# A change to a kernel

A Trainium2 kernel in Tile for eight cores. Each change is traced through the code before it is run; then its result is given, and at the end why.

## The inputs

From the reference program:

~~~python
kernel_name = 'mk_xattn_ffn_d1_seqx_r8_48dec6'
~~~

The reference program's inputs, by name, type and shape, before any split over the cores:

~~~text
x: bfloat16 [64, 64, 128]
ctx_1024: bfloat16 [64, 64, 128]
L0_xattn_Wq: bfloat16 [128, 128]
L0_xattn_bq: bfloat16 [128]
L0_xattn_Wk: bfloat16 [128, 128]
L0_xattn_bk: bfloat16 [128]
L0_xattn_Wv: bfloat16 [128, 128]
L0_xattn_bv: bfloat16 [128]
L0_xattn_Wo: bfloat16 [128, 128]
L0_xattn_bo: bfloat16 [128]
L0_ffn_gate_w: bfloat16 [8, 128]
L0_ffn_w1: bfloat16 [8, 128, 448]
L0_ffn_w2: bfloat16 [8, 448, 128]
L0_ffn_w3: bfloat16 [8, 128, 448]
~~~

## The kernel

This version passes the check below.

~~~python
import ml_dtypes
import numpy as np
import concourse.bass as bass
import concourse.tile as tile
from concourse import mybir
from concourse.libnrt import (
    PhysicalAddress,
    get_dma_mask_from_physical,
    logical_to_physical_core_id,
)
BF = mybir.dt.bfloat16
F32 = mybir.dt.float32
ALU = mybir.AluOpType
ACTF = mybir.ActivationFunctionType
AX = mybir.AxisListType
ENG = mybir.EngineType
NP = 4
EPS = 1e-5
CAP = 20
SCALE = float(1.0 / np.sqrt(8.0))
def input_shard_spec():
    eight = ("core_a", "core_b", "hbm")
    return {"x": (eight, None, None), "ctx_1024": (eight, None, None)}
def _constants():
    i = np.arange(128)
    ident = np.eye(128, dtype=np.float32)
    tri = ((i[:, None] // 64 == i[None, :] // 64) & (i[:, None] <= i[None, :])).astype(np.float32)
    kmask = np.repeat((i[:, None] // 8) % 8 == np.arange(8)[None, :], 64, axis=1).astype(np.float32)
    slot = np.arange(40)
    mine = slot[None, :] // CAP == i[:, None] // 64
    code = np.where(mine, slot[None, :] % CAP + 1, -1).astype(np.float32)
    codes = np.repeat(code[:, :, None], 8, axis=2).reshape(128, 320)
    first = np.concatenate([ident, -ident], axis=1).astype(ml_dtypes.bfloat16)
    third = np.concatenate([tri, codes], axis=1).astype(ml_dtypes.bfloat16)
    return first, kmask.astype(ml_dtypes.bfloat16), third
def kernel(tc, ins, outs):
    nc = tc.nc
    out = outs[0]
    V, S, G, T = nc.vector, nc.scalar, nc.gpsimd, nc.tensor
    first, second, third = _constants()
    c1_dram = nc.inline_tensor(first, name="consts_a")
    c2_dram = nc.inline_tensor(second, name="consts_b")
    c3_dram = nc.inline_tensor(third, name="consts_c")
    with (
        tc.sbuf_pool(name="keep", bufs=1) as keep,
        tc.sbuf_pool(name="work", bufs=2) as work,
        tc.psum_pool(name="psa", bufs=4) as psa,
        tc.psum_pool(name="psm", bufs=2) as psm,
        tc.psum_pool(name="psf", bufs=2) as psf,
    ):
        def bankA(shape, dt=F32):
            return psa.tile(shape, dt, tag="bankA", name="bankA")
        def bankM(shape, dt=F32):
            return psm.tile(shape, dt, tag="bankM", name="bankM")
        def bankF(shape, dt=F32):
            return psf.tile(shape, dt, tag="bankF", name="bankF")
        x_sb = keep.tile([128, NP, 128], BF, name="x_sb")
        c_sb = keep.tile([128, 2, 2, 128], BF, name="c_sb")
        c1 = keep.tile([128, 256], BF, name="c1")
        c2 = keep.tile([128, 512], BF, name="c2")
        c3 = keep.tile([128, 128 + 320], BF, name="c3")
        w_sb = keep.tile([128, 4, 128], BF, name="w_sb")
        bias = keep.tile([128, 3], BF, name="bias")
        bo = keep.tile([1, 128], BF, name="bo")
        gw = keep.tile([8, 128], BF, name="gw")
        w1 = keep.tile([128, 8, 512], BF, name="w1")
        w3 = keep.tile([128, 8, 512], BF, name="w3")
        w2 = keep.tile([128, 8, 4, 128], BF, name="w2")
        def tok(ap):
            return ap.rearrange("b s d -> (b s) d").rearrange("(p t) d -> t p d", t=128)
        def pairs(ap):
            return ap.rearrange("b s d -> (b s) d").rearrange("(h m y) d -> m h y d", m=128, y=2)
        xv, cv = tok(ins["x"]), pairs(ins["ctx_1024"])
        nc.sync.dma_start(out=c1[:], in_=c1_dram[:, :])
        nc.scalar.dma_start(out=c_sb[:], in_=cv)
        nc.sync.dma_start(out=x_sb[:, 0:2], in_=xv[:, 0:2])
        nc.scalar.dma_start(out=w_sb[:, 1, :], in_=ins["L0_xattn_Wk"][:, :])
        nc.sync.dma_start(out=bias[:, 1:2], in_=ins["L0_xattn_bk"][:].unsqueeze(1))
        nc.scalar.dma_start(out=w_sb[:, 0, :], in_=ins["L0_xattn_Wq"][:, :])
        nc.sync.dma_start(out=bias[:, 0:1], in_=ins["L0_xattn_bq"][:].unsqueeze(1))
        nc.sync.dma_start(out=c2[:], in_=c2_dram[:, :])
        nc.sync.dma_start(out=x_sb[:, 2:4], in_=xv[:, 2:4])
        nc.sync.dma_start(out=w_sb[:, 2, :], in_=ins["L0_xattn_Wv"][:, :])
        nc.sync.dma_start(out=w_sb[:, 3, :], in_=ins["L0_xattn_Wo"][:, :])
        nc.sync.dma_start(out=c3[:], in_=c3_dram[:, :])
        nc.gpsimd.dma_start(out=bias[:, 2:3], in_=ins["L0_xattn_bv"][:].unsqueeze(1))
        nc.gpsimd.dma_start(out=bo[:], in_=ins["L0_xattn_bo"][:].unsqueeze(0))
        nc.gpsimd.dma_start(out=gw[:], in_=ins["L0_ffn_gate_w"][:, :])
        for h in range(2):
            e = slice(4 * h, 4 * h + 4)
            nc.sync.dma_start(out=w1[:, e, 0:448], in_=ins["L0_ffn_w1"][e].rearrange("e d f -> d e f"))
            nc.sync.dma_start(out=w3[:, e, 0:448], in_=ins["L0_ffn_w3"][e].rearrange("e d f -> d e f"))
            for q in range(4):
                nc.sync.dma_start(
                    out=w2[:, 4 * h + q, 0:3],
                    in_=ins["L0_ffn_w2"][4 * h + q, 0:384].rearrange("(c p) d -> p c d", p=128),
                )
            nc.sync.dma_start(
                out=w2[0:64, e, 3], in_=ins["L0_ffn_w2"][e, 384:448].rearrange("e p d -> p e d")
            )
        S.preload_act_table_set("natural_log_exp_and_others")
        ident = c1[:, 0:128]
        nident = c1[:, 128:256]
        kmask = c2[:].rearrange("p (j k) -> p j k", j=8)
        tri = c3[:, 0:128]
        codes = c3[:, 128:448].rearrange("p (c e) -> p c e", e=8)
        warm = keep.tile([128, 512], BF, name="warm")
        eps = keep.tile([128, 1], F32, name="eps")
        vbd = keep.tile([128, 8, 8, 2, 9], BF, name="vbd")
        ones = keep.tile([1, 128], BF, name="ones")
        comb = keep.tile([128, NP, 8, 64], BF, name="comb")
        gbuf = [keep.tile([128, 4, 2, 64], BF, name=f"gbuf{k}") for k in range(3)]
        wT = keep.tile([128, 4, 128], BF, name="wT")
        cT = keep.tile([128, NP, 128], BF, name="cT")
        kT = keep.tile([128, NP, 128], BF, name="kT")
        kx = keep.tile([128, 8, 8, 64], BF, name="kx")
        qT = keep.tile([128, NP, 128], BF, name="qT")
        xT = keep.tile([128, NP, 128], BF, name="xT")
        xn = keep.tile([128, NP, 128], BF, name="xn")
        cb = keep.tile([1, 128], BF, name="cb")
        gT = keep.tile([128, 8], BF, name="gT")
        wqT, wkT, wvT, woT = (wT[:, n, :] for n in range(4))
        st1 = keep.tile([128, NP, 6], F32, name="st1")
        mv1 = keep.tile([128, NP, 2], F32, name="mv1")
        rs1 = keep.tile([128, NP], F32, name="rs1")
        x1 = keep.tile([128, NP, 128], BF, name="x1")
        xn2 = keep.tile([128, NP, 128], BF, name="xn2")
        lg = keep.tile([128, NP, 8], F32, name="lg")
        top = keep.tile([128, NP, 8], F32, name="top")
        sel = keep.tile([128, NP, 8], BF, name="sel")
        posk = keep.tile([128, NP, 8], BF, name="posk")
        disp = keep.tile([128, NP, 40, 8], BF, name="disp")
        xd = keep.tile([128, 2, 8, 2, 40], BF, name="xd")
        dl = keep.tile([128, NP, 8], F32, name="dl")
        ex = keep.tile([128, NP, 8], F32, name="ex")
        sm = keep.tile([128, NP], F32, name="sm")
        rsm = keep.tile([128, NP], F32, name="rsm")
        pr = keep.tile([128, NP, 8], BF, name="pr")
        cbT = keep.tile([128, 2, 8, 128], BF, name="cbT")
        ob = keep.tile([128, NP, 128], BF, name="ob")
        gath = keep.tile([128, 2, 8, 2, 128], BF, name="gath")
        def fills():
            V.memset(warm[:], 0.0)
            V.memset(eps[:], EPS)
            V.memset(vbd[:], 0.0)
            for j2 in range(2):
                V.memset(vbd[64 * j2 : 64 * j2 + 64, :, :, j2, 8:9], 1.0)
            V.memset(ones[:], 1.0)
            G.memset(w1[:, :, 448:512], 0.0)
            G.memset(w3[:, :, 448:512], 0.0)
            G.memset(w2[64:128, :, 3], 0.0)
            for g in gbuf:
                G.memset(g[:], 0.0)
            G.memset(comb[:], 0.0)
        def keep_warm(n):
            pz = bankM([128, 512])
            for k in range(n):
                T.matmul(pz[:], warm[:, 0:128], warm[:])
        def load_w(n):
            pw = bankM([128, 128], BF)
            T.transpose(pw[:], w_sb[:, n, :], ident)
            S.copy(wT[:, n], pw[:])
        def load_ctx(h):
            pc = bankF([128, 2, 128], BF)
            for y in range(2):
                T.transpose(pc[:, y, :], c_sb[:, h, y, :], ident)
            V.tensor_copy(
                cT[:, 2 * h : 2 * h + 2].rearrange("d p (b y i) -> d (p b) y i", b=2, y=2),
                pc[:].rearrange("d y (b i) -> d b y i", b=4),
            )
        def keys(p0, p1):
            n = p1 - p0
            pk = bankA([128, n, 128])
            T.matmul(pk[:].rearrange("d p t -> d (p t)"), wkT, cT[:, p0:p1].rearrange("d p t -> d (p t)"))
            S.activation(kT[:, p0:p1], pk[:], ACTF.Identity, bias=bias[:, 1:2])
        def mask_keys(eng, p):
            return eng.tensor_tensor(
                kx[:, 2 * p : 2 * p + 2],
                kT[:, p].rearrange("d (b k) -> d b k", b=2).unsqueeze(2).broadcast_to([128, 2, 8, 64]),
                kmask.unsqueeze(1).broadcast_to([128, 2, 8, 64]),
                ALU.mult,
            )
        def stats1(p0, p1):
            for p in range(p0, p1):
                V.bn_stats(st1[:, p], x_sb[:, p, :])
                V.bn_aggr(mv1[:, p], st1[:, p])
            S.activation(rs1[:, p0:p1], mv1[:, p0:p1, 1], ACTF.Ln, bias=eps[:])
            S.activation(rs1[:, p0:p1], rs1[:, p0:p1], ACTF.Exp, scale=-0.5)
        def norm1(p):
            V.tensor_scalar(
                xn[:, p, :], x_sb[:, p, :], mv1[:, p, 0:1], rs1[:, p : p + 1], ALU.subtract, ALU.mult
            )
        def queries(p0, p1):
            n = p1 - p0
            px = bankF([128, n, 128], BF)
            for p in range(p0, p1):
                T.transpose(px[:, p - p0, :], xn[:, p, :], ident)
            S.copy(xT[:, p0:p1], px[:])
            pq = bankA([128, n, 128])
            T.matmul(pq[:].rearrange("d p t -> d (p t)"), wqT, xT[:, p0:p1].rearrange("d p t -> d (p t)"))
            S.activation(qT[:, p0:p1], pq[:], ACTF.Identity, bias=bias[:, 0:1])
        def values():
            pv = bankA([128, 8, 8, 8])
            for b in range(8):
                cols = cT[:].rearrange("d p t -> d (p t)")[:, 64 * b : 64 * b + 64]
                for j2 in range(2):
                    T.matmul(
                        pv[64 * j2 : 64 * j2 + 64, b],
                        cols,
                        wvT.rearrange("d (h j e) -> d h j e", j=2, e=8)[:, :, j2],
                    )
            for j2 in range(2):
                r = slice(64 * j2, 64 * j2 + 64)
                S.copy(vbd[r, :, :, j2, 0:8], pv[r])
        def out_bias():
            pcb = bankM([1, 128])
            T.matmul(pcb[:], bias[:, 2:3], woT)
            V.tensor_tensor(cb[:], pcb[:], bo[:], ALU.add)
            pg = bankM([128, 8], BF)
            T.transpose(pg[:], gw[:], ident[0:8, 0:8])
            V.tensor_copy(gT[:], pg[:])
        A = [dict() for p in range(NP)]
        def scores(p):
            a = A[p]
            a["sc"] = [bankA([128, 8, 64]) for r in range(2)]
            for b2 in range(2):
                for r in range(2):
                    rows = slice(64 * r, 64 * r + 64)
                    T.matmul(
                        a["sc"][r][64 * b2 : 64 * b2 + 64],
                        qT[rows, p, 64 * b2 : 64 * b2 + 64],
                        kx[rows, 2 * p + b2].rearrange("d j k -> d (j k)"),
                    )
            a["mx"] = work.tile([128, 2, 8], BF, name="mx", tag="mx")
            a["pT"] = work.tile([128, 2, 4, 2, 64], BF, name="pT", tag="pT")
        def maxes(p, r):
            V.tensor_reduce(A[p]["mx"][:, r], A[p]["sc"][r][:], AX.X, ALU.max)
        def scores_t(p):
            a = A[p]
            a["st"] = [bankA([128, 4, 2, 64]) for r in range(2)]
            for jp in range(4):
                for b2 in range(2):
                    for r in range(2):
                        rows = slice(64 * r, 64 * r + 64)
                        T.matmul(
                            a["st"][r][:, jp, b2],
                            kx[rows, 2 * p + b2, 2 * jp : 2 * jp + 2].rearrange("d j k -> d (j k)"),
                            qT[rows, p, 64 * b2 : 64 * b2 + 64],
                            start=jp == 0 and b2 == 0,
                            stop=False,
                        )
        def expo(p, r):
            a = A[p]
            for jp in range(4):
                for j2 in range(2):
                    h = 2 * jp + j2
                    T.matmul(
                        a["st"][r][64 * j2 : 64 * j2 + 64, jp],
                        a["mx"][:, r, h : h + 1].broadcast_to([128, 64]),
                        nident,
                        start=False,
                        stop=jp == 3,
                    )
            S.activation(a["pT"][:, r], a["st"][r][:], ACTF.Exp, scale=SCALE)
        def av(p, r):
            a = A[p]
            if r == 0:
                a["po"] = bankM([128, 8, 2, 9])
            for jp in range(4):
                for b2 in range(2):
                    T.matmul(
                        a["po"][64 * b2 : 64 * b2 + 64, 4 * r + jp],
                        a["pT"][:, r, jp, b2],
                        vbd[:, 2 * p + b2, 4 * r + jp].rearrange("k j d -> k (j d)"),
                    )
        def norm(p):
            a = A[p]
            rec = work.tile([128, 8, 2], F32, name="rec", tag="rec")
            V.reciprocal(rec[:], a["po"][:, :, :, 8])
            a["on"] = work.tile([128, 8, 2, 8], BF, name="on", tag="on")
            V.tensor_tensor(
                a["on"][:],
                a["po"][:, :, :, 0:8],
                rec[:].unsqueeze(3).broadcast_to([128, 8, 2, 8]),
                ALU.mult,
            )
        def turn_o(p):
            a = A[p]
            pot = bankM([128, 128], BF)
            T.transpose(pot[:], a["on"][:].rearrange("q h j d -> q (h j d)"), ident)
            a["oT"] = work.tile([128, 128], BF, name="oT", tag="oT")
            S.copy(a["oT"][:], pot[:])
        def project(p):
            a = A[p]
            a["py"] = bankF([128, 128])
            T.matmul(a["py"][:], ident, x_sb[:, p, :], start=True, stop=False)
            T.matmul(a["py"][:], ones[:], cb[:], start=False, stop=False)
            T.matmul(a["py"][:], a["oT"][:], woT, start=False, stop=True)
        def stats2(p):
            a = A[p]
            st2 = work.tile([128, 6], F32, name="ln_st", tag="ln_st")
            a["mv"] = work.tile([128, 2], F32, name="ln_mv", tag="ln_mv")
            V.bn_stats(st2[:], a["py"][:])
            V.bn_aggr(a["mv"][:], st2[:])
        def rstd2(p):
            a = A[p]
            a["rs"] = work.tile([128, 1], F32, name="ln_rs", tag="ln_rs")
            S.activation(a["rs"][:], a["mv"][:, 1:2], ACTF.Ln, bias=eps[:])
            S.activation(a["rs"][:], a["rs"][:], ACTF.Exp, scale=-0.5)
            S.copy(x1[:, p, :], a["py"][:])
        def norm2(p):
            a = A[p]
            nb = work.tile([128, 1], F32, name="ln_nb", tag="ln_nb")
            V.scalar_tensor_tensor(nb[:], a["mv"][:, 0:1], -1.0, a["rs"][:], ALU.mult, ALU.mult)
            S.activation(xn2[:, p, :], a["py"][:], ACTF.Identity, bias=nb[:], scale=a["rs"][:])
        def turn_x(p):
            a = A[p]
            pxt = bankF([128, 128], BF)
            T.transpose(pxt[:], xn2[:, p, :], ident)
            a["x2T"] = work.tile([128, 128], BF, name="x2T", tag="x2T")
            S.copy(a["x2T"][:], pxt[:])
        def logits(p):
            plg = bankF([128, 8])
            T.matmul(plg[:], A[p]["x2T"][:], gT[:])
            V.tensor_copy(lg[:, p], plg[:])
            V.max(top[:, p, :], lg[:, p, :])
        sh = [128, 2, 8]
        def select(h):
            hp = slice(2 * h, 2 * h + 2)
            V.tensor_tensor(sel[:, hp], lg[:, hp], top[:, hp, 1:2].broadcast_to(sh), ALU.is_ge)
            V.tensor_tensor(dl[:, hp], lg[:, hp], top[:, hp, 0:1].broadcast_to(sh), ALU.subtract)
            S.activation(ex[:, hp], dl[:, hp], ACTF.Exp)
            ppos = bankM([128, 2, 8])
            T.matmul(ppos[:], tri, sel[:, hp])
            V.tensor_tensor(posk[:, hp], ppos[:], sel[:, hp], ALU.mult)
        def dispatch(p):
            V.tensor_tensor(
                disp[:, p],
                posk[:, p].unsqueeze(1).broadcast_to([128, 40, 8]),
                codes,
                ALU.is_equal,
            )
            pd = bankA([128, 40, 8])
            T.matmul(pd[:], xn2[:, p, :], disp[:, p])
            S.copy(xd[:, p // 2, :, p % 2, :], pd[:].rearrange("d c e -> d e c"))
        def probs(h):
            hp = slice(2 * h, 2 * h + 2)
            V.tensor_reduce(sm[:, hp], ex[:, hp], AX.X, ALU.add)
            V.reciprocal(rsm[:, hp], sm[:, hp])
            V.tensor_tensor(pr[:, hp], ex[:, hp], rsm[:, hp].unsqueeze(2).broadcast_to(sh), ALU.mult)
            for p in (2 * h, 2 * h + 1):
                G.tensor_tensor(
                    comb[:, p, :, 0:40],
                    disp[:, p].rearrange("t c e -> t e c"),
                    pr[:, p].unsqueeze(2).broadcast_to([128, 8, 40]),
                    ALU.mult,
                )
        def combine_weights(h):
            pct = bankM([128, 8, 128], BF)
            for p2 in range(2):
                for e in range(8):
                    T.transpose(pct[64 * p2 : 64 * p2 + 64, e, :], comb[:, 2 * h + p2, e, :], ident)
            V.tensor_copy(cbT[:, h], pct[:])
        X = [dict() for k in range(16)]
        PF = [None, None]
        def residual(h):
            PF[h] = [bankF([128, 128]) for p2 in range(2)]
            for p2 in range(2):
                T.matmul(PF[h][p2][:], ident, x1[:, 2 * h + p2, :], start=True, stop=False)
        def hidden(k):
            h, e = divmod(k, 8)
            a = X[k]
            a["h1"] = bankA([128, 4, 80])
            a["h3"] = bankA([128, 4, 80])
            rhs = xd[:, h, e].rearrange("d p c -> d (p c)")
            for c in range(4):
                T.matmul(a["h1"][:, c, :], w1[:, e, 128 * c : 128 * c + 128], rhs)
            for c in range(4):
                T.matmul(a["h3"][:, c, :], w3[:, e, 128 * c : 128 * c + 128], rhs)
        def gate(k):
            a = X[k]
            sl = work.tile([128, 4, 80], BF, name="sl", tag="sl")
            S.activation(sl[:], a["h1"][:], ACTF.Silu)
            a["g"] = gbuf[k % 3]
            V.tensor_tensor(
                a["g"][:, :, :, 0:40],
                a["h3"][:].rearrange("f k (p c) -> f k p c", p=2),
                sl[:].rearrange("f k (p c) -> f k p c", p=2),
                ALU.mult,
            )
        def down(k):
            a, e = X[k], k % 8
            pe = bankM([128, 128])
            for c in range(4):
                T.matmul(
                    pe[:], a["g"][:, c].rearrange("f p c -> f (p c)"), w2[:, e, c, :],
                    start=c == 0, stop=c == 3,
                )
            a["eo"] = work.tile([128, 128], BF, name="eo", tag="eo")
            S.copy(a["eo"][:], pe[:])
        def combine(k):
            h, e = divmod(k, 8)
            for p2 in range(2):
                r = slice(64 * p2, 64 * p2 + 64)
                T.matmul(PF[h][p2][:], cbT[r, h, e, :], X[k]["eo"][r, :], start=False, stop=e == 7)
        def finish(h):
            S.copy(ob[:, 2 * h, :], PF[h][0][:])
            V.tensor_copy(ob[:, 2 * h + 1, :], PF[h][1][:])
        rows = out.rearrange("b s d -> (b s) d").rearrange("(r h p t) d -> t h r p d", r=8, h=2, t=128)
        def gather(cc, h):
            arr = cc.sems[h]
            hp = slice(2 * h, 2 * h + 2)
            for arm in tc.SwitchCoreId([ENG.Pool, ENG.SP], n=256):
                rank = arm.logical % 8
                if rank == 0:
                    nc.sync.dma_start(out=rows[:, h, 0], in_=ob[:, hp])
                    inc = 0
                    for r in range(1, 8):
                        src = logical_to_physical_core_id(
                            arm.logical % 128 + r, arm.node_id_4 & 1, trn_type="TRN2"
                        )
                        inc += get_dma_mask_from_physical(src, arm.pa.phys).bit_count()
                    if h == 0:
                        cc.wait_entry_barrier(synchronizes=[gath[:]])
                    cc.wait_inc(arr, inc, acquire=[gath[:, h]])
                    for p in range(2):
                        nc.sync.dma_start(out=rows[:, h, 1:8, p], in_=gath[:, h, 1:8, p])
                else:
                    root = logical_to_physical_core_id(
                        arm.logical % 128 - rank, arm.node_id_4 & 1, trn_type="TRN2"
                    )
                    to = PhysicalAddress.from_phys(root, node_id=arm.node_id_4)
                    cc.remote_dma(
                        gath[:, h, rank], ob[:, hp], remote_sem=arr, pid=to.pnc, routing_id=to.rid,
                        dma_engine_mask=get_dma_mask_from_physical(arm.pa.phys, root),
                    )
        fills()
        with tc.manual_schedule(engines={ENG.PE, ENG.Activation, ENG.DVE}):
            keep_warm(5)
            load_w(1)
            load_ctx(0)
            load_ctx(1)
            keys(0, 1)
            stats1(0, 1)
            load_w(0)
            keys(1, 2)
            norm1(0)
            queries(0, 1)
            mask_keys(V, 0)
            stats1(1, 2)
            norm1(1)
            scores(0)
            keys(2, 4)
            dve_keys = mask_keys(V, 1)
            queries(1, 2)
            scores_t(0)
            load_w(2)
            for p in (2, 3):
                i = mask_keys(G, p)
                tc.add_manual_dep(
                    i.ins,
                    dve_keys.ins.name,
                    mybir.DependencyInfo(mybir.DependencyClass.Sync, mybir.DependencyReason.DATA),
                    reason="shared port",
                )
            values()
            load_w(3)
            for i in range(NP):
                maxes(i, 0)
                expo(i, 0)
                if i > 0:
                    norm(i - 1)
                    turn_o(i - 1)
                else:
                    stats1(2, 4)
                maxes(i, 1)
                expo(i, 1)
                if i == 0:
                    norm1(2)
                    norm1(3)
                    out_bias()
                if i > 1:
                    norm2(i - 2)
                if i > 0:
                    project(i - 1)
                if i + 1 < NP:
                    scores(i + 1)
                av(i, 0)
                if i == 0:
                    queries(2, 4)
                if i > 0:
                    stats2(i - 1)
                    rstd2(i - 1)
                if i > 1:
                    turn_x(i - 2)
                if i + 1 < NP:
                    scores_t(i + 1)
                av(i, 1)
                if i > 1:
                    logits(i - 2)
            norm(3)
            turn_o(3)
            norm2(2)
            project(3)
            turn_x(2)
            stats2(3)
            rstd2(3)
            logits(2)
            norm2(3)
            select(0)
            turn_x(3)
            dispatch(0)
            dispatch(1)
            logits(3)
            probs(0)
            select(1)
        with tc.collective(replica_groups=[list(range(8))], shared_outs=[gath[:]], sems=2) as cc:
            with tc.manual_schedule(engines={ENG.PE, ENG.Activation, ENG.DVE}):
                residual(0)
                hidden(0)
                dispatch(2)
                dispatch(3)
                hidden(1)
                gate(0)
                probs(1)
                combine_weights(0)
                for k in range(16):
                    if k + 1 < 16:
                        gate(k + 1)
                    down(k)
                    if k + 2 < 16:
                        hidden(k + 2)
                    if k > 0:
                        combine(k - 1)
                    if k == 4:
                        combine_weights(1)
                    if k == 8:
                        finish(0)
                        residual(1)
                combine(15)
                finish(1)
            gather(cc, 0)
            gather(cc, 1)
~~~

## The check

Each version is built for the chip and then run in the instruction-level simulator with its race detector on. The run must end, and the outputs must be finite and agree with the reference within bounds. A version can fail by a data race, a semaphore race, a deadlock, NaN or inf, wrong values, a read of memory that it has not written, or a refusal by the build. The simulator fills memory that was never written with NaN and refuses most reads of bytes that still belong to an earlier tile. Tile gives a tile its slot at its first write; tiles of one tag take their slots in the order in which the code first writes them, while other ready work may be reordered; a deadlock over slots is found when the kernel is built.

## Change 1, to the kernel above

~~~diff
--- before.py
+++ after.py
@@ -25,39 +25,36 @@
     i = np.arange(128)
     ident = np.eye(128, dtype=np.float32)
     tri = ((i[:, None] // 64 == i[None, :] // 64) & (i[:, None] <= i[None, :])).astype(np.float32)
-    kmask = np.repeat((i[:, None] // 8) % 8 == np.arange(8)[None, :], 64, axis=1).astype(np.float32)
+    qmask = ((i[:, None] // 8) % 8 == np.arange(8)[None, :]).astype(np.float32)
     slot = np.arange(40)
     mine = slot[None, :] // CAP == i[:, None] // 64
     code = np.where(mine, slot[None, :] % CAP + 1, -1).astype(np.float32)
     codes = np.repeat(code[:, :, None], 8, axis=2).reshape(128, 320)
-    first = np.concatenate([ident, -ident], axis=1).astype(ml_dtypes.bfloat16)
+    first = np.concatenate([ident, -ident, qmask], axis=1).astype(ml_dtypes.bfloat16)
     third = np.concatenate([tri, codes], axis=1).astype(ml_dtypes.bfloat16)
-    return first, kmask.astype(ml_dtypes.bfloat16), third
+    return first, third
 def kernel(tc, ins, outs):
     nc = tc.nc
     out = outs[0]
     V, S, G, T = nc.vector, nc.scalar, nc.gpsimd, nc.tensor
-    first, second, third = _constants()
+    first, third = _constants()
     c1_dram = nc.inline_tensor(first, name="consts_a")
-    c2_dram = nc.inline_tensor(second, name="consts_b")
-    c3_dram = nc.inline_tensor(third, name="consts_c")
+    c3_dram = nc.inline_tensor(third, name="consts_b")
     with (
         tc.sbuf_pool(name="keep", bufs=1) as keep,
         tc.sbuf_pool(name="work", bufs=2) as work,
-        tc.psum_pool(name="psa", bufs=4) as psa,
-        tc.psum_pool(name="psm", bufs=2) as psm,
-        tc.psum_pool(name="psf", bufs=2) as psf,
+        tc.psum_pool(name="ps", bufs=1) as ps,
     ):
-        def bankA(shape, dt=F32):
-            return psa.tile(shape, dt, tag="bankA", name="bankA")
-        def bankM(shape, dt=F32):
-            return psm.tile(shape, dt, tag="bankM", name="bankM")
-        def bankF(shape, dt=F32):
-            return psf.tile(shape, dt, tag="bankF", name="bankF")
+        turn = {}
+        def bank(kind, shape, dt=F32):
+            ids = {"sc": (0, 1), "st": (2, 3, 4), "m": (5, 6)}.get(kind, (kind,))
+            n = turn.get(kind, 0)
+            turn[kind] = n + 1
+            k = ids[n % len(ids)]
+            return ps.tile(shape, dt, tag=f"bank{k}", name=f"bank{k}")
         x_sb = keep.tile([128, NP, 128], BF, name="x_sb")
         c_sb = keep.tile([128, 2, 2, 128], BF, name="c_sb")
-        c1 = keep.tile([128, 256], BF, name="c1")
-        c2 = keep.tile([128, 512], BF, name="c2")
+        c1 = keep.tile([128, 264], BF, name="c1")
         c3 = keep.tile([128, 128 + 320], BF, name="c3")
         w_sb = keep.tile([128, 4, 128], BF, name="w_sb")
         bias = keep.tile([128, 3], BF, name="bias")
@@ -73,14 +70,14 @@
         xv, cv = tok(ins["x"]), pairs(ins["ctx_1024"])
         nc.sync.dma_start(out=c1[:], in_=c1_dram[:, :])
         nc.scalar.dma_start(out=c_sb[:], in_=cv)
-        nc.sync.dma_start(out=x_sb[:, 0:2], in_=xv[:, 0:2])
-        nc.scalar.dma_start(out=w_sb[:, 1, :], in_=ins["L0_xattn_Wk"][:, :])
+        nc.sync.dma_start(out=w_sb[:, 1, :], in_=ins["L0_xattn_Wk"][:, :])
+        nc.scalar.dma_start(out=x_sb[:, 0:1], in_=xv[:, 0:1])
         nc.sync.dma_start(out=bias[:, 1:2], in_=ins["L0_xattn_bk"][:].unsqueeze(1))
-        nc.scalar.dma_start(out=w_sb[:, 0, :], in_=ins["L0_xattn_Wq"][:, :])
+        nc.sync.dma_start(out=w_sb[:, 0, :], in_=ins["L0_xattn_Wq"][:, :])
         nc.sync.dma_start(out=bias[:, 0:1], in_=ins["L0_xattn_bq"][:].unsqueeze(1))
-        nc.sync.dma_start(out=c2[:], in_=c2_dram[:, :])
+        nc.sync.dma_start(out=x_sb[:, 1:2], in_=xv[:, 1:2])
+        nc.sync.dma_start(out=w_sb[:, 2, :], in_=ins["L0_xattn_Wv"][:, :])
         nc.sync.dma_start(out=x_sb[:, 2:4], in_=xv[:, 2:4])
-        nc.sync.dma_start(out=w_sb[:, 2, :], in_=ins["L0_xattn_Wv"][:, :])
         nc.sync.dma_start(out=w_sb[:, 3, :], in_=ins["L0_xattn_Wo"][:, :])
         nc.sync.dma_start(out=c3[:], in_=c3_dram[:, :])
         nc.gpsimd.dma_start(out=bias[:, 2:3], in_=ins["L0_xattn_bv"][:].unsqueeze(1))
@@ -101,7 +98,7 @@
         S.preload_act_table_set("natural_log_exp_and_others")
         ident = c1[:, 0:128]
         nident = c1[:, 128:256]
-        kmask = c2[:].rearrange("p (j k) -> p j k", j=8)
+        qmask = c1[:, 256:264]
         tri = c3[:, 0:128]
         codes = c3[:, 128:448].rearrange("p (c e) -> p c e", e=8)
         warm = keep.tile([128, 512], BF, name="warm")
@@ -109,7 +106,11 @@
         vbd = keep.tile([128, 8, 8, 2, 9], BF, name="vbd")
         ones = keep.tile([1, 128], BF, name="ones")
         comb = keep.tile([128, NP, 8, 64], BF, name="comb")
-        gbuf = [keep.tile([128, 4, 2, 64], BF, name=f"gbuf{k}") for k in range(3)]
+        gbuf = [keep.tile([128, 2, 2, 64], BF, name=f"gbuf{k}") for k in range(6)]
+        kmask = keep.tile([128, 8, 64], BF, name="kmask")
+        x1f = keep.tile([128, NP, 128], F32, name="x1f")
+        ebase = keep.tile([128, 16], F32, name="ebase")
+        mhalf = keep.tile([128, 1], F32, name="mhalf")
         wT = keep.tile([128, 4, 128], BF, name="wT")
         cT = keep.tile([128, NP, 128], BF, name="cT")
         kT = keep.tile([128, NP, 128], BF, name="kT")
@@ -142,26 +143,28 @@
         def fills():
             V.memset(warm[:], 0.0)
             V.memset(eps[:], EPS)
-            V.memset(vbd[:], 0.0)
+            V.memset(mhalf[:], -0.5)
+            V.memset(ebase[:], float(np.e))
+            V.memset(ones[:], 1.0)
+            G.memset(vbd[:], 0.0)
             for j2 in range(2):
-                V.memset(vbd[64 * j2 : 64 * j2 + 64, :, :, j2, 8:9], 1.0)
-            V.memset(ones[:], 1.0)
+                G.memset(vbd[64 * j2 : 64 * j2 + 64, :, :, j2, 8:9], 1.0)
             G.memset(w1[:, :, 448:512], 0.0)
             G.memset(w3[:, :, 448:512], 0.0)
             G.memset(w2[64:128, :, 3], 0.0)
             for g in gbuf:
                 G.memset(g[:], 0.0)
             G.memset(comb[:], 0.0)
-        def keep_warm(n):
-            pz = bankM([128, 512])
+        def keep_warm(kind, n, cols=512):
+            pz = bank(kind, [128, 512])
             for k in range(n):
-                T.matmul(pz[:], warm[:, 0:128], warm[:])
+                T.matmul(pz[:, 0:cols], warm[:, 0:128], warm[:, 0:cols])
         def load_w(n):
-            pw = bankM([128, 128], BF)
+            pw = bank("m", [128, 128], BF)
             T.transpose(pw[:], w_sb[:, n, :], ident)
             S.copy(wT[:, n], pw[:])
         def load_ctx(h):
-            pc = bankF([128, 2, 128], BF)
+            pc = bank("m", [128, 2, 128], BF)
             for y in range(2):
                 T.transpose(pc[:, y, :], c_sb[:, h, y, :], ident)
             V.tensor_copy(
@@ -170,14 +173,14 @@
             )
         def keys(p0, p1):
             n = p1 - p0
-            pk = bankA([128, n, 128])
+            pk = bank("st", [128, n, 128])
             T.matmul(pk[:].rearrange("d p t -> d (p t)"), wkT, cT[:, p0:p1].rearrange("d p t -> d (p t)"))
             S.activation(kT[:, p0:p1], pk[:], ACTF.Identity, bias=bias[:, 1:2])
         def mask_keys(eng, p):
             return eng.tensor_tensor(
                 kx[:, 2 * p : 2 * p + 2],
                 kT[:, p].rearrange("d (b k) -> d b k", b=2).unsqueeze(2).broadcast_to([128, 2, 8, 64]),
-                kmask.unsqueeze(1).broadcast_to([128, 2, 8, 64]),
+                kmask[:].unsqueeze(1).broadcast_to([128, 2, 8, 64]),
                 ALU.mult,
             )
         def stats1(p0, p1):
@@ -190,17 +193,17 @@
             V.tensor_scalar(
                 xn[:, p, :], x_sb[:, p, :], mv1[:, p, 0:1], rs1[:, p : p + 1], ALU.subtract, ALU.mult
             )
-        def queries(p0, p1):
+        def queries(p0, p1, kind="st"):
             n = p1 - p0
-            px = bankF([128, n, 128], BF)
+            px = bank("m", [128, n, 128], BF)
             for p in range(p0, p1):
                 T.transpose(px[:, p - p0, :], xn[:, p, :], ident)
             S.copy(xT[:, p0:p1], px[:])
-            pq = bankA([128, n, 128])
+            pq = bank(kind, [128, n, 128])
             T.matmul(pq[:].rearrange("d p t -> d (p t)"), wqT, xT[:, p0:p1].rearrange("d p t -> d (p t)"))
             S.activation(qT[:, p0:p1], pq[:], ACTF.Identity, bias=bias[:, 0:1])
         def values():
-            pv = bankA([128, 8, 8, 8])
+            pv = bank("st", [128, 8, 8, 8])
             for b in range(8):
                 cols = cT[:].rearrange("d p t -> d (p t)")[:, 64 * b : 64 * b + 64]
                 for j2 in range(2):
@@ -213,16 +216,16 @@
                 r = slice(64 * j2, 64 * j2 + 64)
                 S.copy(vbd[r, :, :, j2, 0:8], pv[r])
         def out_bias():
-            pcb = bankM([1, 128])
+            pcb = bank("m", [1, 128])
             T.matmul(pcb[:], bias[:, 2:3], woT)
             V.tensor_tensor(cb[:], pcb[:], bo[:], ALU.add)
-            pg = bankM([128, 8], BF)
+            pg = bank("m", [128, 8], BF)
             T.transpose(pg[:], gw[:], ident[0:8, 0:8])
             V.tensor_copy(gT[:], pg[:])
         A = [dict() for p in range(NP)]
         def scores(p):
             a = A[p]
-            a["sc"] = [bankA([128, 8, 64]) for r in range(2)]
+            a["sc"] = [bank("sc", [128, 8, 64]) for r in range(2)]
             for b2 in range(2):
                 for r in range(2):
                     rows = slice(64 * r, 64 * r + 64)
@@ -231,13 +234,13 @@
                         qT[rows, p, 64 * b2 : 64 * b2 + 64],
                         kx[rows, 2 * p + b2].rearrange("d j k -> d (j k)"),
                     )
-            a["mx"] = work.tile([128, 2, 8], BF, name="mx", tag="mx")
-            a["pT"] = work.tile([128, 2, 4, 2, 64], BF, name="pT", tag="pT")
+            a["mx"] = [work.tile([128, 8], BF, name=f"mx{r}", tag=f"mx{r}") for r in range(2)]
+            a["pT"] = [work.tile([128, 4, 2, 64], BF, name=f"pT{r}", tag=f"pT{r}") for r in range(2)]
         def maxes(p, r):
-            V.tensor_reduce(A[p]["mx"][:, r], A[p]["sc"][r][:], AX.X, ALU.max)
+            V.tensor_reduce(A[p]["mx"][r][:], A[p]["sc"][r][:], AX.X, ALU.max)
         def scores_t(p):
             a = A[p]
-            a["st"] = [bankA([128, 4, 2, 64]) for r in range(2)]
+            a["st"] = [bank("st", [128, 4, 2, 64]) for r in range(2)]
             for jp in range(4):
                 for b2 in range(2):
                     for r in range(2):
@@ -249,28 +252,29 @@
                             start=jp == 0 and b2 == 0,
                             stop=False,
                         )
-        def expo(p, r):
+        def less_max(p, r):
             a = A[p]
             for jp in range(4):
                 for j2 in range(2):
                     h = 2 * jp + j2
                     T.matmul(
                         a["st"][r][64 * j2 : 64 * j2 + 64, jp],
-                        a["mx"][:, r, h : h + 1].broadcast_to([128, 64]),
+                        a["mx"][r][:, h : h + 1].broadcast_to([128, 64]),
                         nident,
                         start=False,
                         stop=jp == 3,
                     )
-            S.activation(a["pT"][:, r], a["st"][r][:], ACTF.Exp, scale=SCALE)
+        def expo(p, r):
+            S.activation(A[p]["pT"][r][:], A[p]["st"][r][:], ACTF.Exp, scale=SCALE)
         def av(p, r):
             a = A[p]
             if r == 0:
-                a["po"] = bankM([128, 8, 2, 9])
+                a["po"] = bank(7, [128, 8, 2, 9])
             for jp in range(4):
                 for b2 in range(2):
                     T.matmul(
                         a["po"][64 * b2 : 64 * b2 + 64, 4 * r + jp],
-                        a["pT"][:, r, jp, b2],
+                        a["pT"][r][:, jp, b2],
                         vbd[:, 2 * p + b2, 4 * r + jp].rearrange("k j d -> k (j d)"),
                     )
         def norm(p):
@@ -284,43 +288,48 @@
                 rec[:].unsqueeze(3).broadcast_to([128, 8, 2, 8]),
                 ALU.mult,
             )
-        def turn_o(p):
-            a = A[p]
-            pot = bankM([128, 128], BF)
+        def turn_o(p, copy):
+            a = A[p]
+            pot = bank("m", [128, 128], BF)
             T.transpose(pot[:], a["on"][:].rearrange("q h j d -> q (h j d)"), ident)
             a["oT"] = work.tile([128, 128], BF, name="oT", tag="oT")
-            S.copy(a["oT"][:], pot[:])
-        def project(p):
-            a = A[p]
-            a["py"] = bankF([128, 128])
-            T.matmul(a["py"][:], ident, x_sb[:, p, :], start=True, stop=False)
-            T.matmul(a["py"][:], ones[:], cb[:], start=False, stop=False)
-            T.matmul(a["py"][:], a["oT"][:], woT, start=False, stop=True)
+            copy(a["oT"][:], pot[:])
+        def project(p, copy):
+            py = bank("m", [128, 128])
+            T.matmul(py[:], ident, x_sb[:, p, :], start=True, stop=False)
+            T.matmul(py[:], ones[:], cb[:], start=False, stop=False)
+            T.matmul(py[:], A[p]["oT"][:], woT, start=False, stop=True)
+            copy(x1f[:, p, :], py[:])
+            G.tensor_copy(x1[:, p, :], x1f[:, p, :])
         def stats2(p):
             a = A[p]
             st2 = work.tile([128, 6], F32, name="ln_st", tag="ln_st")
             a["mv"] = work.tile([128, 2], F32, name="ln_mv", tag="ln_mv")
-            V.bn_stats(st2[:], a["py"][:])
+            V.bn_stats(st2[:], x1f[:, p, :])
             V.bn_aggr(a["mv"][:], st2[:])
         def rstd2(p):
             a = A[p]
             a["rs"] = work.tile([128, 1], F32, name="ln_rs", tag="ln_rs")
             S.activation(a["rs"][:], a["mv"][:, 1:2], ACTF.Ln, bias=eps[:])
             S.activation(a["rs"][:], a["rs"][:], ACTF.Exp, scale=-0.5)
-            S.copy(x1[:, p, :], a["py"][:])
+        def rstd2_pool(p):
+            a = A[p]
+            a["rs"] = work.tile([128, 1], F32, name="ln_rs", tag="ln_rs")
+            V.tensor_scalar(a["rs"][:], a["mv"][:, 1:2], EPS, None, ALU.add)
+            G.tensor_tensor(a["rs"][:], a["rs"][:], mhalf[:], ALU.pow)
         def norm2(p):
             a = A[p]
-            nb = work.tile([128, 1], F32, name="ln_nb", tag="ln_nb")
-            V.scalar_tensor_tensor(nb[:], a["mv"][:, 0:1], -1.0, a["rs"][:], ALU.mult, ALU.mult)
-            S.activation(xn2[:, p, :], a["py"][:], ACTF.Identity, bias=nb[:], scale=a["rs"][:])
-        def turn_x(p):
-            a = A[p]
-            pxt = bankF([128, 128], BF)
+            V.tensor_scalar(
+                xn2[:, p, :], x1f[:, p, :], a["mv"][:, 0:1], a["rs"][:], ALU.subtract, ALU.mult
+            )
+        def turn_x(p, copy):
+            a = A[p]
+            pxt = bank("m", [128, 128], BF)
             T.transpose(pxt[:], xn2[:, p, :], ident)
             a["x2T"] = work.tile([128, 128], BF, name="x2T", tag="x2T")
-            S.copy(a["x2T"][:], pxt[:])
+            copy(a["x2T"][:], pxt[:])
         def logits(p):
-            plg = bankF([128, 8])
+            plg = bank("m", [128, 8])
             T.matmul(plg[:], A[p]["x2T"][:], gT[:])
             V.tensor_copy(lg[:, p], plg[:])
             V.max(top[:, p, :], lg[:, p, :])
@@ -328,19 +337,28 @@
         def select(h):
             hp = slice(2 * h, 2 * h + 2)
             V.tensor_tensor(sel[:, hp], lg[:, hp], top[:, hp, 1:2].broadcast_to(sh), ALU.is_ge)
+            ppos = bank("m", [128, 2, 8])
+            T.matmul(ppos[:], tri, sel[:, hp])
             V.tensor_tensor(dl[:, hp], lg[:, hp], top[:, hp, 0:1].broadcast_to(sh), ALU.subtract)
+            V.tensor_tensor(posk[:, hp], ppos[:], sel[:, hp], ALU.mult)
+        def exp_probs(h):
+            hp = slice(2 * h, 2 * h + 2)
             S.activation(ex[:, hp], dl[:, hp], ACTF.Exp)
-            ppos = bankM([128, 2, 8])
-            T.matmul(ppos[:], tri, sel[:, hp])
-            V.tensor_tensor(posk[:, hp], ppos[:], sel[:, hp], ALU.mult)
-        def dispatch(p):
+        def exp_probs_pool(h):
+            hp = slice(2 * h, 2 * h + 2)
+            G.tensor_tensor(
+                ex[:, hp].rearrange("t p e -> t (p e)"), ebase[:],
+                dl[:, hp].rearrange("t p e -> t (p e)"), ALU.pow,
+            )
+        def slots(p):
             V.tensor_tensor(
                 disp[:, p],
                 posk[:, p].unsqueeze(1).broadcast_to([128, 40, 8]),
                 codes,
                 ALU.is_equal,
             )
-            pd = bankA([128, 40, 8])
+        def dispatch(p):
+            pd = bank("m", [128, 40, 8])
             T.matmul(pd[:], xn2[:, p, :], disp[:, p])
             S.copy(xd[:, p // 2, :, p % 2, :], pd[:].rearrange("d c e -> d e c"))
         def probs(h):
@@ -355,8 +373,8 @@
                     pr[:, p].unsqueeze(2).broadcast_to([128, 8, 40]),
                     ALU.mult,
                 )
-        def combine_weights(h):
-            pct = bankM([128, 8, 128], BF)
+        def combine_weights(h, kind):
+            pct = bank(kind, [128, 8, 128], BF)
             for p2 in range(2):
                 for e in range(8):
                     T.transpose(pct[64 * p2 : 64 * p2 + 64, e, :], comb[:, 2 * h + p2, e, :], ident)
@@ -364,14 +382,14 @@
         X = [dict() for k in range(16)]
         PF = [None, None]
         def residual(h):
-            PF[h] = [bankF([128, 128]) for p2 in range(2)]
+            PF[h] = [bank(p2, [128, 128]) for p2 in range(2)]
             for p2 in range(2):
                 T.matmul(PF[h][p2][:], ident, x1[:, 2 * h + p2, :], start=True, stop=False)
         def hidden(k):
             h, e = divmod(k, 8)
             a = X[k]
-            a["h1"] = bankA([128, 4, 80])
-            a["h3"] = bankA([128, 4, 80])
+            a["h1"] = bank(2 + 2 * (k % 2), [128, 4, 80])
+            a["h3"] = bank(3 + 2 * (k % 2), [128, 4, 80])
             rhs = xd[:, h, e].rearrange("d p c -> d (p c)")
             for c in range(4):
                 T.matmul(a["h1"][:, c, :], w1[:, e, 128 * c : 128 * c + 128], rhs)
@@ -379,30 +397,35 @@
                 T.matmul(a["h3"][:, c, :], w3[:, e, 128 * c : 128 * c + 128], rhs)
         def gate(k):
             a = X[k]
-            sl = work.tile([128, 4, 80], BF, name="sl", tag="sl")
-            S.activation(sl[:], a["h1"][:], ACTF.Silu)
-            a["g"] = gbuf[k % 3]
-            V.tensor_tensor(
-                a["g"][:, :, :, 0:40],
-                a["h3"][:].rearrange("f k (p c) -> f k p c", p=2),
-                sl[:].rearrange("f k (p c) -> f k p c", p=2),
-                ALU.mult,
-            )
+            a["g"] = []
+            for u in range(2):
+                sl = work.tile([128, 2, 80], BF, name=f"sl{u}", tag=f"sl{u}")
+                S.activation(sl[:], a["h1"][:, 2 * u : 2 * u + 2], ACTF.Silu)
+                g = gbuf[2 * (k % 3) + u]
+                V.tensor_tensor(
+                    g[:, :, :, 0:40],
+                    a["h3"][:, 2 * u : 2 * u + 2].rearrange("f k (p c) -> f k p c", p=2),
+                    sl[:].rearrange("f k (p c) -> f k p c", p=2),
+                    ALU.mult,
+                )
+                a["g"].append(g)
         def down(k):
             a, e = X[k], k % 8
-            pe = bankM([128, 128])
+            pe = bank(6 + k % 2, [128, 128])
             for c in range(4):
                 T.matmul(
-                    pe[:], a["g"][:, c].rearrange("f p c -> f (p c)"), w2[:, e, c, :],
+                    pe[:], a["g"][c // 2][:, c % 2].rearrange("f p c -> f (p c)"), w2[:, e, c, :],
                     start=c == 0, stop=c == 3,
                 )
-            a["eo"] = work.tile([128, 128], BF, name="eo", tag="eo")
+            a["eo"] = eos[k % 8]
             S.copy(a["eo"][:], pe[:])
-        def combine(k):
-            h, e = divmod(k, 8)
-            for p2 in range(2):
-                r = slice(64 * p2, 64 * p2 + 64)
-                T.matmul(PF[h][p2][:], cbT[r, h, e, :], X[k]["eo"][r, :], start=False, stop=e == 7)
+        def combine(ks):
+            for k in ks:
+                h, e = divmod(k, 8)
+                for p2 in range(2):
+                    r = slice(64 * p2, 64 * p2 + 64)
+                    T.matmul(PF[h][p2][:], cbT[r, h, e, :], X[k]["eo"][r, :], start=False, stop=e == 7)
+        eos = [keep.tile([128, 128], BF, name=f"eo{k}") for k in range(8)]
         def finish(h):
             S.copy(ob[:, 2 * h, :], PF[h][0][:])
             V.tensor_copy(ob[:, 2 * h + 1, :], PF[h][1][:])
@@ -435,26 +458,29 @@
                         dma_engine_mask=get_dma_mask_from_physical(arm.pa.phys, root),
                     )
         fills()
-        with tc.manual_schedule(engines={ENG.PE, ENG.Activation, ENG.DVE}):
-            keep_warm(5)
+        MAN = {ENG.PE, ENG.Activation, ENG.DVE, ENG.Pool}
+        with tc.manual_schedule(engines=MAN):
+            keep_warm("sc", 5)
+            V.tensor_copy(kmask[:], qmask.unsqueeze(2).broadcast_to([128, 8, 64]))
+            load_ctx(0)
             load_w(1)
-            load_ctx(0)
+            stats1(0, 1)
+            keys(0, 1)
+            load_w(0)
             load_ctx(1)
-            keys(0, 1)
-            stats1(0, 1)
-            load_w(0)
-            keys(1, 2)
             norm1(0)
             queries(0, 1)
             mask_keys(V, 0)
+            keys(1, 2)
             stats1(1, 2)
+            keys(2, 4)
+            scores(0)
+            scores_t(0)
             norm1(1)
-            scores(0)
-            keys(2, 4)
+            queries(1, 2)
+            maxes(0, 0)
+            load_w(2)
             dve_keys = mask_keys(V, 1)
-            queries(1, 2)
-            scores_t(0)
-            load_w(2)
             for p in (2, 3):
                 i = mask_keys(G, p)
                 tc.add_manual_dep(
@@ -463,81 +489,101 @@
                     mybir.DependencyInfo(mybir.DependencyClass.Sync, mybir.DependencyReason.DATA),
                     reason="shared port",
                 )
+            less_max(0, 0)
+            expo(0, 0)
+            maxes(0, 1)
             values()
+            stats1(2, 4)
             load_w(3)
             for i in range(NP):
-                maxes(i, 0)
-                expo(i, 0)
-                if i > 0:
-                    norm(i - 1)
-                    turn_o(i - 1)
-                else:
-                    stats1(2, 4)
-                maxes(i, 1)
-                expo(i, 1)
+                if i + 1 < NP:
+                    scores(i + 1)
+                less_max(i, 1)
                 if i == 0:
                     norm1(2)
                     norm1(3)
                     out_bias()
+                    queries(2, 4, "m")
+                if i > 0:
+                    norm(i - 1)
+                if i > 1:
+                    stats2(i - 2)
+                    rstd2(i - 2)
+                expo(i, 1)
+                av(i, 0)
+                if i > 0:
+                    turn_o(i - 1, S.copy)
+                if i > 2:
+                    logits(i - 3)
+                if i + 1 < NP:
+                    scores_t(i + 1)
+                    maxes(i + 1, 0)
                 if i > 1:
                     norm2(i - 2)
                 if i > 0:
-                    project(i - 1)
+                    project(i - 1, S.copy)
+                if i > 1:
+                    turn_x(i - 2, S.copy)
                 if i + 1 < NP:
-                    scores(i + 1)
-                av(i, 0)
-                if i == 0:
-                    queries(2, 4)
-                if i > 0:
-                    stats2(i - 1)
-                    rstd2(i - 1)
-                if i > 1:
-                    turn_x(i - 2)
-                if i + 1 < NP:
-                    scores_t(i + 1)
+                    less_max(i + 1, 0)
+                    maxes(i + 1, 1)
+                    expo(i + 1, 0)
                 av(i, 1)
-                if i > 1:
-                    logits(i - 2)
+            logits(1)
             norm(3)
-            turn_o(3)
-            norm2(2)
-            project(3)
-            turn_x(2)
-            stats2(3)
-            rstd2(3)
-            logits(2)
-            norm2(3)
             select(0)
-            turn_x(3)
+            turn_o(3, V.tensor_copy)
+            stats2(2)
+            rstd2(2)
+            exp_probs(0)
+            S.preload_act_table_set("silu_and_others")
+            slots(0)
+            slots(1)
+            project(3, V.tensor_copy)
             dispatch(0)
             dispatch(1)
+            stats2(3)
+            rstd2_pool(3)
+            norm2(2)
+            turn_x(2, S.copy)
+            probs(0)
+            logits(2)
+            hidden(0)
+            norm2(3)
+            turn_x(3, V.tensor_copy)
             logits(3)
-            probs(0)
             select(1)
         with tc.collective(replica_groups=[list(range(8))], shared_outs=[gath[:]], sems=2) as cc:
-            with tc.manual_schedule(engines={ENG.PE, ENG.Activation, ENG.DVE}):
-                residual(0)
-                hidden(0)
-                dispatch(2)
-                dispatch(3)
+            with tc.manual_schedule(engines=MAN):
                 hidden(1)
                 gate(0)
-                probs(1)
-                combine_weights(0)
+                slots(2)
+                slots(3)
+                exp_probs_pool(1)
                 for k in range(16):
                     if k + 1 < 16:
                         gate(k + 1)
                     down(k)
                     if k + 2 < 16:
                         hidden(k + 2)
-                    if k > 0:
-                        combine(k - 1)
-                    if k == 4:
-                        combine_weights(1)
+                    if k == 0:
+                        dispatch(2)
+                        dispatch(3)
+                    if k == 2:
+                        combine_weights(0, 0)
+                        residual(0)
+                    if k == 5:
+                        combine(range(0, 4))
+                        probs(1)
                     if k == 8:
+                        combine(range(4, 8))
                         finish(0)
+                    if k == 9:
+                        combine_weights(1, 0)
                         residual(1)
-                combine(15)
+                    if k == 13:
+                        combine(range(8, 12))
+                combine(range(12, 16))
                 finish(1)
             gather(cc, 0)
             gather(cc, 1)
~~~

### Trace

1. Hunks in order.
   - Constants: `kmask` leaves DRAM. `qmask` [128,8] joins `first`, and c1 is 264 wide.
   - PSUM: three pools become one, `bufs=1`, tags bank0..bank7. Kind "sc" rotates 0,1; "st" rotates 2,3,4; "m" rotates 5,6; integers name a bank directly.
   - Input DMAs are reordered and x_sb is split 0:1, 1:2, 2:4.
   - New SBUF tiles: six `gbuf`, `kmask`, `x1f`, `ebase`, `mhalf`, eight `eo`.
   - The vbd memsets move to G.
   - `mx` and `pT` are split per r; `less_max` leaves `expo`.
   - `project` copies to x1f, and G casts it to x1.
   - New `rstd2_pool` and `exp_probs_pool` use pow; `norm2` moves to V.
   - `select`, `slots` and `dispatch` are split. `gate` works in halves. `combine` takes a range.
   - Pool joins the manual schedule, and the whole order is rewritten.

2. Constants. 128+128+8 = 264 matches c1. `qmask` holds `(i//8)%8 == j`, and `V.tensor_copy(kmask[:], qmask.unsqueeze(2).broadcast_to(...))` repeats it 64 times, giving the old values. It precedes both V and G `mask_keys`. x_sb pairs 0, 1 and 2:4 are all loaded, and w_sb 1, 0, 2, 3 likewise.

3. Space. Eight tags of one bank each fill the eight PSUM banks exactly. The largest tiles are 2 KiB (`[128,8,64]` F32, `[128,8,128]` BF). SBUF growth is a few KiB on a small total.

4. With one slot per tag, can a first write wait for a release that sits later on the same queue? The opening:
   - pz takes 0, ctx0 m0→5, w1 m1→6, keys01 st0→2, w0 m2→5, ctx1 m3→6.
   - queries0 takes px m4→5 and pq st1→3; keys12 st2→4; keys24 st3→2.
   - scores(0) takes sc1→1 and sc2→0; scores_t(0) takes st4→3 and st5→4.
   - queries1 takes m5→6 and st6→2; w2 m6→5; values st7→3; w3 m7→6.

   The only tight one is values on bank 3, which holds st[0] of pair 0. `less_max(0,0)` and `expo(0,0)` stand before `values()`, and `maxes(0,0)` stands before them on V. No later instruction is needed.

5. Loop, i=0. scores(1) takes 1 and 0, freed by maxes(0,0) and maxes(0,1), both already issued. out_bias takes m8→5 and m9→6, and queries(2,4,"m") takes m10→5 and m11→6, each behind V copies. av(0,0) opens bank 7. scores_t(1) takes st8→4 and st9→2: bank 4 is freed by expo(0,1), which is earlier on ACT and needs only `less_max(0,1)`, earlier on PE.

   i=1. scores_t(2) takes 3 (values) and 4 (pair 1 r0, freed by expo(1,0) at the end of trip 0). The next po in bank 7 waits for `norm(0)`, which precedes on V and reads sums finished by av(0,1).

   i=2. scores_t(3) takes 2 (expo(1,1)) and 3 (expo(2,0)), both issued. "m": turn_o1 14→5, project1 15→6, turn_x0 16→5.

   i=3. turn_o2 17→6, logits0 18→5, project2 19→6, turn_x1 20→5. Each previous reader is an S or V copy issued earlier. The chain holds.

6. Tail: logits1 21→6, ppos 22→5, turn_o3 23→6, project3 24→5, dispatch 25→6 and 26→5, turn_x2 27→6, logits2 28→5, turn_x3 29→6, logits3 30→5, ppos 31→6. V runs posk, then the oT copy, stats2(2), slots, the x1f copy and stats2(3). rstd2(2) on ACT needs stats2(2), which V issues before `norm2(2)`. ln_mv and ln_rs have two slots: pairs 2 and 3 live together, and pairs 0 and 1 were released by norm2(0) and norm2(1).

7. FFN.
   - hidden(0) takes 2,3, freed by expo(3,0) and expo(3,1). hidden(1) takes 4,5; bank 5 is freed by the logits(3) copy.
   - k=0: down(0) takes 6 after posk. dispatch(2) is m32→5, which is h3 of expert 1. Is it read by then? `gate(k + 1)` with k=0 reads it and is issued first. dispatch(3) m33→6 waits for the eo(0) copy, ahead of it on ACT.
   - k=1: down takes 7; hidden(3) takes bank 5 after the xd copy.
   - k=2: combine_weights(0) takes bank 0, free since maxes(3,1). residual(0) waits for the cbT copy, then takes 0 and 1.
   - k=9: combine_weights(1) follows finish(0) from k=8.

   hidden(8) is issued at k=6, well after dispatch(2) and dispatch(3).

8. Does `eos[k % 8]` get overwritten before it is combined? down(8) writes eos[0]; combine(0) was issued at k=5. down(12) writes eos[4]; combine(4) was at k=8. down(15) writes eos[7], likewise after k=8. combine(8..11) comes at k=13, after their downs; the last range follows down(15). Every k is combined once, with stop at e=7. For gbuf, index `2 * (k % 3) + u` reuses a buffer three experts later, after its down.

9. Accumulation flags. `start=jp == 0 and b2 == 0` opens each st bank, and less_max adds to it. Between them, matmuls go only to other banks; in particular `queries(1,2)` uses 6 and 2 while pair 0 sits in 3 and 4. The PSUM page says first_mm clears only its own bank, so the partial scores survive. Likewise PF in 0 and 1 sees no other tile until finish. The two row tiles of `scores` and of `combine` write different banks, as that page requires.

10. Operands. G touches only SBUF: x1f, rs, mhalf, ebase, dl, kmask among others. `V.tensor_scalar(rs, var, EPS, None, add)` then `pow` by −0.5 gives the inverse deviation. `ebase` to the power dl gives exp(dl), base first as needed. ebase, mhalf and dl are written beforehand, all F32. Is pow legal in a Pool tensor_tensor? The Trainium skill does not say. The norm2 scalars are F32 [128,1]. Sum reductions stay F32.

11. Tables. After `preload_act_table_set("silu_and_others")` ACT runs only Silu and copies; the ScalarE page puts copy in every set. The last Exp (`exp_probs(0)`) and Ln precede it.

12. Pool order: vbd memsets and fills, masks 2 and 3 (kT from keys(2,4)), x1 casts, rstd2_pool(3), comb 0 and 1, exp_probs_pool(1), comb 2 and 3. rstd2_pool(3) comes before probs(0), so `norm2(3)` has its source without waiting on later V work. `S.copy(vbd...)` overwrites after the memsets, ordered by Tile. The manual dependency on dve_keys points backward.

13. Weighing. No fault is established. Riskiest is dispatch(2) taking bank 5 amid the experts, closed by `gate(k + 1)` issued before it in trip k=0. What remains open is pow on Pool. The forecast is a pass.

Verdict before the run: it passes the check (chance of passing: 80 in 100).

### Result

The version passed the check.

## Why change 1 passed

A near version deadlocked:

~~~text
concourse.bass_interp.DeadlockException: Deadlock detected!
Tile bank4_371 (needed by I-372, InstMatmult from kernel.py::203) is waiting for a slot of tag 'bank4' (without tag= or offset=, a tile's tag is its name) of pool 'ps' (bufs=1); all of that tag's slots are held by bank4_272.
If the tiles on a line above must be live at the same time, raise bufs= for their tag or give some of them another tag.
Core 0, ins I-373, InstActivation from kernel.py::204 deadlocked waiting for instruction I-372, InstMatmult from kernel.py::203 to complete in instruction I-373
[cut]
~~~

From that version to this one:

~~~diff
--- before.py
+++ after.py
@@ -48,5 +48,5 @@
         turn = {}
         def bank(kind, shape, dt=F32):
-            ids = {"sc": (0, 1), "st": (2, 3, 4), "m": (5, 6, 7)}.get(kind, (kind,))
+            ids = {"sc": (0, 1), "st": (2, 3, 4), "m": (5, 6)}.get(kind, (kind,))
             n = turn.get(kind, 0)
             turn[kind] = n + 1
@@ -194,5 +194,5 @@
                 xn[:, p, :], x_sb[:, p, :], mv1[:, p, 0:1], rs1[:, p : p + 1], ALU.subtract, ALU.mult
             )
-        def queries(p0, p1):
+        def queries(p0, p1, kind="st"):
             n = p1 - p0
             px = bank("m", [128, n, 128], BF)
@@ -200,5 +200,5 @@
                 T.transpose(px[:, p - p0, :], xn[:, p, :], ident)
             S.copy(xT[:, p0:p1], px[:])
-            pq = bank("st", [128, n, 128])
+            pq = bank(kind, [128, n, 128])
             T.matmul(pq[:].rearrange("d p t -> d (p t)"), wqT, xT[:, p0:p1].rearrange("d p t -> d (p t)"))
             S.activation(qT[:, p0:p1], pq[:], ACTF.Identity, bias=bias[:, 0:1])
@@ -270,5 +270,5 @@
             a = A[p]
             if r == 0:
-                a["po"] = bank("m", [128, 8, 2, 9])
+                a["po"] = bank(7, [128, 8, 2, 9])
             for jp in range(4):
                 for b2 in range(2):
@@ -504,5 +504,5 @@
                     norm1(3)
                     out_bias()
-                    queries(2, 4)
+                    queries(2, 4, "m")
                 if i > 0:
                     norm(i - 1)
~~~

The tightest place is `queries(2, 4, "m")` in trip 0. On Activation its qT activation is issued before `expo(0, 1)`, while pair 0's second score bank is still waiting for that `expo`.

Counting "st" tiles gives 2, 3, 4, 2 for the keys and first queries, 3 and 4 for `scores_t(0)`, 2 for `queries(1, 2)` and 3 for `values()`. The next is bank 4. In the near version `pq = bank("st", ...)` took it. Its matmul (I-372) needed the slot held by bank4_272, by this count `a["st"][1]` of pair 0. The last reader of that tile, `expo(0, 1)`, stands behind the activation I-373 on Activation, and I-373 waits for I-372. That closes the cycle. The message names I-372, I-373 and the holder; the link through `expo(0, 1)` comes from the printed order.

Here `pq` is the twelfth "m" tile, in bank 6, whose previous reader `V.tensor_copy(gT[:], pg[:])` needs nothing later on Activation. Bank 4 goes to `scores_t(1)`, issued after `expo(0, 1)`. Moving `po` to bank 7 also keeps that long-lived tile out of the "m" rotation; what would happen otherwise with this `pq` is not run.

The rule is the message's, one slot per tag, plus the order in the code.

The trace in hindsight. The forecast was right. Step 5 decided it, with "m10→5 and m11→6" for the queries and bank 4 freed by `expo(0,1)` before `scores_t(1)`. It never remarked that "st" would have closed a cycle there.

Step 5 is false in "each behind V copies": bank 5 was last read by `V.tensor_tensor(cb[:], pcb[:], bo[:], ALU.add)`, and only bank 6 by a V copy. Trip 1's `turn_o(0)` (bank 5) and `project(0)` (bank 6) were left out; bank 6 then waits for the queries' `S.activation`, already issued. Neither slip changes the result.

The other bank and expert counts recount correctly. Step 10's doubt over pow on Pool is settled for the build and simulator only; on a chip it is not run.

To carry over. When PSUM pools become rotating single-slot tags under a manual schedule, count each tag's tiles and check that the last reader of the held tile is not queued behind an instruction that waits for the new tile's writer.
